# A change to a kernel

A Trainium2 kernel in Tile for eight cores. Each change is traced through the code before it is run; then its result is given, and at the end why.

## The inputs

From the reference program:

~~~python
kernel_name = 'mk_macaron_d1_jaxref_r8_2eb955'
~~~

The reference program's inputs, by name, type and shape, before any split over the cores:

~~~text
L0_attn_x: bfloat16 [4, 1024, 128]
L0_attn_Wq_down: bfloat16 [128, 1024]
L0_attn_Wk_down: bfloat16 [128, 1024]
L0_attn_Wv_down: bfloat16 [128, 1024]
L0_attn_Wq_up_c: bfloat16 [64, 4]
L0_attn_Wq_up_e: bfloat16 [64, 4]
L0_attn_Wk_up_c: bfloat16 [64, 4]
L0_attn_Wk_up_e: bfloat16 [64, 4]
L0_attn_Wv_up: bfloat16 [64, 8]
L0_attn_Wc: bfloat16 [128, 128]
L0_ffn_gate_w: bfloat16 [8, 128]
L0_ffn_gate_b: bfloat16 [8]
L0_ffn_expert_w: bfloat16 [8, 128, 128]
L0_ffn_expert_b: bfloat16 [8, 128]
~~~

## The kernel

This version passes the check below. Lines that stand in the diff are not repeated here, as marked.

~~~python
import numpy as np
import ml_dtypes
import concourse.bass as bass
from concourse import mybir
F32 = mybir.dt.float32
BF = mybir.dt.bfloat16
HF = mybir.dt.float16
ACT = mybir.ActivationFunctionType
ALU = mybir.AluOpType
ENG = mybir.EngineType
# ... lines 11 to 16 stand in the diff
    return {
        "L0_attn_x": (("core_a", "core_b"), None, None),
        "L0_attn_Wq_down": (None, eight),
        "L0_attn_Wk_down": (None, eight),
        "L0_attn_Wv_down": (None, eight),
    }
def _consts():
    p = np.arange(128)
# ... lines 25 to 31 stand in the diff
        perm[2 * np.arange(64) + i, i, 64 + np.arange(64)] = 1.0
# ... lines 33 to 45 stand in the diff
    return out.astype(np.float16)
def kernel(tc, ins, outs):
    nc = tc.nc
    out = outs[0]
    x_in = ins["L0_attn_x"]
    mm = nc.tensor.matmul
    dve, act, pool = nc.vector, nc.scalar, nc.gpsimd
    pid = nc.partition_id(engines=[ENG.SP, ENG.DVE])
    half = pid % 2
    peer = pid // 2 * 2 + (1 - half)
    own_tiles = (half, 3 - half, 4 + half, 7 - half)
    cst_d = nc.inline_tensor(_consts())
# ... lines 58 to 64 stand in the diff
        xall = sb.tile([128, 8, 128], BF, name="xall")
        xv = x_in[0].rearrange("(t p) d -> p t d", p=128)
        cst = sb.tile([128, cst_d.shape[1]], BF, name="cst")
        tab = sb.tile([128, 1026], HF, name="tab")
        gw = sb.tile([8, 128], BF, name="gw")
        gb = sb.tile([128, 8], BF, name="gb")
# ... lines 71 to 116 stand in the diff
        def ln_rstd(mv, rs, a, b):
            act.activation(rs[:, a:b], mv[:, a:b, 1], ACT.Ln, bias=1e-5)
            act.activation(rs[:, a:b], rs[:, a:b], ACT.Exp, scale=-0.5)
        def ln_apply(src, mv, rs, t, xn):
            dve.tensor_scalar(xn, src, mv[:, t, 0:1], rs[:, t : t + 1], ALU.subtract, ALU.mult)
        def gate_logits(gp, xnT):
# ... lines 123 to 171 stand in the diff
        mx1 = sb.tile([128, 4, 8], F32, name="mx1")
        for s in range(4):
            dve.max(mx1[:, s, :], gp1[:, s, :])
        oh1 = sb.tile([128, 4, 8], BF, name="oh1")
        dve.tensor_tensor(oh1[:], gp1[:], mx1[:, :, 1:2].to_broadcast([128, 4, 8]), ALU.is_ge)
        cp1 = ps.tile([128, 8], F32, tag="y1", bufs=1, name="cp1")
        cnt1 = sb.tile([128, 8], F32, name="cnt1")
        R1 = sb.tile([128, 8, 512], BF, name="R1")
        zps = [None] * 4
        def z_mm(i):
            if i % 2 == 0:
                zps[i // 2] = ps.tile([128, 2, 512], F32, tag="s", name="zp")
            mm(zps[i // 2][:, i % 2, :], weT[:, i, :], xnT1[:], start=True, stop=True)
        def z_relu(i, eng):
            z = zps[i // 2][:, i % 2, :]
            if eng is act:
                act.activation(R1[:, i, :], z, ACT.Relu, bias=bias[:, i : i + 1])
            else:
                dve.tensor_scalar(R1[:, i, :], z, bias[:, i : i + 1], 0.0, ALU.add, ALU.max)
        z_mm(0)
        for s in range(4):
# ... lines 193 to 279 stand in the diff
            yield
# ... lines 281 to 325 stand in the diff
            act.activation(P[:], sp[:], ACT.Exp, bias=EXP_SHIFT, scale=SCALE)
            if un[4]:
                dve.tensor_tensor(P[:], P[:], tri[:, None, :].to_broadcast([128, 8, 128]), ALU.mult)
            return P
        def values(un, P):
            q, k, vv, s, diag, both, u = un
            yb, si = s // 2, s % 2
            start = Y[yb] is None
            if start:
                Y[yb] = ps.tile([128, 2, 16, 9], F32, tag=f"y{yb}", bufs=1, name=f"Y{yb}")
            for j in range(8):
                h = 8 * u + j
                o = Y[yb][:, :, h, :] if both else Y[yb][:, si, h, :]
                mm(o, P[:, j, :], vv(h), start=start and j == 0, stop=False, skip_group_check=True)
        x2 = [sb.tile([128, 2, 128], F32, name=f"x2{g}") for g in range(2)]
# ... lines 341 to 401 stand in the diff
                dve.tensor_copy(cnt2[0][:], cp[:])
# ... lines 403 to 413 stand in the diff
        def add(q, k, vv, s, diag=False, both=False):
            for u in range(2):
                units.append((q, k, vv, s, diag, both, u))
# ... lines 417 to 557 stand in the diff
        for g in range(2):
            for r in range(2):
                for i in range(8):
                    mm(
                        f2[g][:, r, :].rearrange("p (j i) -> p i j", i=8)[:, i, :],
                        R2[g][:, i, r::2],
                        cf2[:],
                        start=False,
                        stop=True,
                        skip_group_check=True,
                    )
            if g == 0:
                dve.tensor_copy(fin[:, g], f2[g][:])
            else:
                act.copy(fin[:, g], f2[g][:])
        with tc.collective(replica_groups=GROUPS, shared_outs=[every[0][:], every[1][:]], sems=2) as cc:
            for g in range(2):
                inc = cc.remote_dma_broadcast_einops(
                    every[g][:],
                    fin[:, g].rearrange("p r d -> p (r d)"),
                    remote_sem=cc.sems[g],
                    repeat="R p f -> S p R f",
                )
            for g in range(2):
                cc.wait_inc(cc.sems[g], inc, acquire=[every[g][:]])
        ov = out.rearrange("b (t m r) d -> t m b (r d)", m=64, r=2)
        for g in range(2):
            ev = every[g][:].rearrange("p (b a) f -> a p b f", a=2)
            for a in range(2):
                for si in range(2):
                    tile_i = (a, 3 - a, 4 + a, 7 - a)[2 * g + si]
                    (nc.sync if si == 0 else nc.scalar).dma_start(out=ov[tile_i], in_=ev[a, 64 * si : 64 * si + 64])
~~~

## The check

Each version is built for the chip and then run in the instruction-level simulator with its race detector on. The run must end, and the outputs must be finite and agree with the reference within bounds. A version can fail by a data race, a semaphore race, a deadlock, NaN or inf, wrong values, a read of memory that it has not written, or a refusal by the build. The simulator fills memory that was never written with NaN and refuses most reads of bytes that still belong to an earlier tile. Tile gives a tile its slot at its first write; tiles of one tag take their slots in the order in which the code first writes them, while other ready work may be reordered; a deadlock over slots is found when the kernel is built.

## Change 1, to the kernel above

~~~diff
--- before.py
+++ after.py
@@ -11,6 +11,7 @@
 AX = mybir.AxisListType
 GROUPS = [list(range(8))]
 EXP_SHIFT = -30.0
+L_MIN, L_MAX = 1e-30, 1e30
 SCALE = float(1.0 / np.sqrt(8.0))
 def input_shard_spec():
     eight = ("core_a", "core_b", "hbm")
@@ -25,7 +26,7 @@
     ident = np.eye(128)
     tri = (p[None, :] >= p[:, None]).astype(np.float64)
     fold = (p[:, None] % 16 == np.arange(16)[None, :]).astype(np.float64)
-    hm = ((p[:, None] % 64) // 4 == np.arange(16)[None, :]).astype(np.float64)
+    hm = ((p[:, None] % 32) // 8 == np.arange(4)[None, :]).astype(np.float64)
     emask = np.tile(p[:, None] // 16 == np.arange(8)[None, :], (1, 8)).astype(np.float64)
     perm = np.zeros((128, 2, 192))
     for i in range(2):
@@ -33,13 +34,14 @@
     return np.concatenate([ident, tri, fold, hm, emask, perm.reshape(128, 384)], 1).astype(ml_dtypes.bfloat16)
 def _tables():
     inv = 1.0 / 10000.0 ** (np.arange(0, 4, 2, dtype=np.float32) / 4)
+    rows = np.arange(128)
     out = np.zeros((2, 128, 1026), np.float32)
     for half in range(2):
         pos = np.concatenate([np.arange(128) + 128 * t for t in (half, 3 - half, 4 + half, 7 - half)])
-        ang = pos[None, :].astype(np.float32) * inv[np.arange(128) % 2][:, None]
+        ang = pos[None, :].astype(np.float32) * inv[rows % 2][:, None]
         cs = np.stack([np.cos(ang).reshape(128, 4, 128), np.sin(ang).reshape(128, 4, 128)], 2)
-        cs[64:, :, 0] = 1.0
-        cs[64:, :, 1] = 0.0
+        cs[rows % 8 >= 4, :, 0] = 1.0
+        cs[rows % 8 >= 4, :, 1] = 0.0
         out[half, :, 0:1024] = cs.reshape(128, 1024)
         out[half, :, 1024] = float(half == 1)
         out[half, :, 1025] = float(half == 0)
@@ -58,7 +60,7 @@
     tab_d = nc.inline_tensor(_tables())
     with (
         tc.sbuf_pool(name="sb", bufs=1) as sb,
-        tc.sbuf_pool(name="pp", bufs=5) as pp,
+        tc.sbuf_pool(name="pp", bufs=6) as pp,
         tc.psum_pool(name="ps", bufs=2) as ps,
         tc.manual_schedule(engines={ENG.PE, ENG.DVE, ENG.Activation}),
     ):
@@ -71,46 +73,49 @@
         we = sb.tile([128, 8, 128], BF, name="we")
         bias = sb.tile([128, 128], BF, name="bias")
         wd = sb.tile([128, 3, 128], BF, name="wd")
-        up = sb.tile([64, 2, 3, 4], BF, name="up")
+        up = sb.tile([64, 2, 2, 8], BF, name="up")
         upv = sb.tile([64, 8], BF, name="upv")
         wc = sb.tile([128, 128], BF, name="wc")
         pool.memset(gb[:], 0.0)
         pool.memset(bias[:], 0.0)
-        for q, g in ((nc.sync, 0), (nc.scalar, 1), (nc.sync, 2), (nc.scalar, 3)):
-            q.dma_start(out=xall[:, 2 * g : 2 * g + 2, :], in_=xv[:, 2 * g : 2 * g + 2, :])
-        nc.scalar.dma_start(out=cst[:], in_=cst_d[:])
+        pool.memset(up[:], 0.0)
+        act.preload_act_table_set("natural_log_exp_and_others")
+        for g in range(4):
+            nc.sync.dma_start(out=xall[:, 2 * g : 2 * g + 2, :], in_=xv[:, 2 * g : 2 * g + 2, :])
+        nc.sync.dma_start(out=cst[:], in_=cst_d[:])
         nc.sync.dma_start(out=gw[:], in_=ins["L0_ffn_gate_w"][:])
         nc.sync.dma_start(out=gb[0:1, :], in_=ins["L0_ffn_gate_b"][None, :])
-        nc.sync.dma_start(out=we[:], in_=ins["L0_ffn_expert_w"].rearrange("e (j i) d -> (e j) i d", i=8))
-        nc.sync.dma_start(out=bias[:, 0:8], in_=ins["L0_ffn_expert_b"].rearrange("e (j i) -> (e j) i", i=8))
+        nc.scalar.dma_start(out=we[:], in_=ins["L0_ffn_expert_w"].rearrange("e (j i) d -> (e j) i d", i=8))
+        nc.scalar.dma_start(out=bias[:, 0:8], in_=ins["L0_ffn_expert_b"].rearrange("e (j i) -> (e j) i", i=8))
         for i, w in enumerate(("L0_attn_Wk_down", "L0_attn_Wq_down", "L0_attn_Wv_down")):
             nc.sync.dma_start(out=wd[:, i, :], in_=ins[w][:])
         for a, w in enumerate(("k", "q")):
-            nc.scalar.dma_start(out=up[:, a, 0, :], in_=ins[f"L0_attn_W{w}_up_e"][:])
-            nc.scalar.dma_start(out=up[:, a, 2, :], in_=ins[f"L0_attn_W{w}_up_c"][:])
-        nc.scalar.dma_start(out=upv[:], in_=ins["L0_attn_Wv_up"][:])
+            for b, e in enumerate(("e", "c")):
+                pool.dma_start(out=up[:, a, 0, 4 * b : 4 * b + 4], in_=ins[f"L0_attn_W{w}_up_{e}"][:])
+        pool.dma_start(out=upv[:], in_=ins["L0_attn_Wv_up"][:])
         nc.sync.dma_start(out=tab[:], in_=tab_d[bass.ds(half, 1)].rearrange("o p f -> (o p) f"))
         nc.sync.dma_start(out=wc[:], in_=ins["L0_attn_Wc"][:])
-        act.preload_act_table_set("natural_log_exp_and_others")
         ident = cst[:, 0:128]
         tri = cst[:, 128:256]
         fold = cst[:, 256:272]
-        hm = cst[:, 272:288]
-        emask = cst[:, 288:352]
+        hm = cst[:, 272:276]
+        emask = cst[:, 276:340].rearrange("p (r e) -> p r e", e=8)
         onesb = sb.tile([128, 128], BF, name="onesb")
         pool.memset(onesb[:], 1.0)
+        warm = sb.tile([128, 512], BF, name="warm")
+        dve.memset(warm[:], 0.0)
         identh = sb.tile([128, 128], HF, name="identh")
         pool.tensor_copy(identh[:], ident)
         v = sb.tile([128, 4, 16, 9], BF, name="v")
         pool.memset(v[:], 1.0)
-        wkq = sb.tile([128, 4, 2, 8, 8], HF, name="wkq")
-        pool.memset(wkq[:], 0.0)
         for a in range(2):
-            rot = up[:, a, 1, :].rearrange("p (i t) -> p i t", t=2)
-            se = up[:, a, 0, :].rearrange("p (i t) -> p i t", t=2)
+            rot = up[:, a, 1, 0:4].rearrange("p (i t) -> p i t", t=2)
+            se = up[:, a, 0, 0:4].rearrange("p (i t) -> p i t", t=2)
             pool.tensor_scalar(rot[:, :, 0], se[:, :, 1], -1.0, None, ALU.mult)
             pool.tensor_copy(rot[:, :, 1], se[:, :, 0])
-        def ln_stats(src, mv, t, name):
+        hmask = sb.tile([128, 4, 128], HF, name="hmask")
+        pool.tensor_copy(hmask[:], hm[:, :, None].to_broadcast([128, 4, 128]))
+        def bn(src, mv, t, name):
             st = sb.tile([128, 6], F32, name=f"{name}st{t}")
             dve.bn_stats(st[:], src)
             dve.bn_aggr(mv[:, t, :], st[:])
@@ -123,49 +128,55 @@
             mm(gp, onesb[:], gb[:], start=True, stop=False, skip_group_check=True)
             mm(gp, xnT, gwT[:], start=False, stop=True, skip_group_check=True)
         def send_counts(cnt, name):
-            call = sb.tile([128, 8, 8], F32, name=name + "call")
+            call = sb.tile([128, 8, cnt.shape[-1]], F32, name=name + "call")
             with tc.collective(replica_groups=GROUPS, shared_outs=[call[:]], sems=1) as cc:
                 inc = cc.remote_dma_broadcast_einops(call[:], cnt, remote_sem=cc.sems[0], repeat="R p f -> S p R f")
                 cc.wait_inc(cc.sems[0], inc, acquire=[call[:]])
             return call
         def fold_counts(call, name):
-            junk = sb.tile([128, 64], F32, name=name + "junk")
+            junk = sb.tile([128, 8, 8], F32, name=name + "junk")
             tot = sb.tile([128, 1], F32, name=name + "tot")
             dve.scalar_tensor_tensor(
-                junk[:], call[:].rearrange("p r e -> p (r e)"), 0.5 / 8192.0, emask, ALU.mult, ALU.mult, accum_out=tot[:]
+                junk[:], call[:, :, 0:8], 0.5 / 8192.0, emask, ALU.mult, ALU.mult, accum_out=tot[:]
             )
             cf = sb.tile([128, 16], BF, name=name + "cf")
             dve.tensor_scalar(cf[:], fold, tot[:], None, ALU.mult)
             return cf
+        wps = ps.tile([128, 512], F32, tag="s", name="wps")
+        for _ in range(12):
+            mm(wps[:], warm[:, 0:128], warm[:], start=True, stop=True)
         xs = sb.tile([128, 4, 128], BF, name="xs")
         mv1 = sb.tile([128, 4, 2], F32, name="mv1")
         rs1 = sb.tile([128, 4], F32, name="rs1")
         xn1 = sb.tile([128, 4, 128], HF, name="xn1")
         xnT1 = sb.tile([128, 512], HF, name="xnT1")
         gwT = sb.tile([128, 8], HF, name="gwT")
+        weT = sb.tile([128, 8, 128], BF, name="weT")
+        st1 = [sb.tile([128, 6], F32, name=f"l1st{s}") for s in range(4)]
+        for p in range(2):
+            for s in (2 * p, 2 * p + 1):
+                dve.tensor_copy(xs[:, s : s + 1, :], xall[:, bass.ds(own_tiles[s], 1), :])
+            for s in (2 * p, 2 * p + 1):
+                dve.bn_stats(st1[s][:], xs[:, s, :])
+            for s in (2 * p, 2 * p + 1):
+                dve.bn_aggr(mv1[:, s, :], st1[s][:])
+            ln_rstd(mv1, rs1, 2 * p, 2 * p + 2)
         tg = ps.tile([128, 8], BF, tag="sc", name="tg")
         nc.tensor.transpose(tg[:], gw[:], ident[0:8, 0:8])
-        for s in range(4):
-            dve.tensor_copy(xs[:, s : s + 1, :], xall[:, bass.ds(own_tiles[s], 1), :])
-            ln_stats(xs[:, s, :], mv1, s, "l1")
-            if s % 2 == 1:
-                ln_rstd(mv1, rs1, s - 1, s + 1)
         tq1 = [ps.tile([128, 2, 128], HF, tag=f"y{h}", bufs=1, name=f"tq1{h}") for h in range(2)]
         for s in range(4):
             ln_apply(xs[:, s, :], mv1, rs1, s, xn1[:, s, :])
+        for s in range(4):
             nc.tensor.transpose(tq1[s // 2][:, s % 2, :], xn1[:, s, :], identh[:])
+        act.copy(xnT1[:, 0:256], tq1[0][:].rearrange("p t d -> p (t d)"))
         dve.tensor_copy(gwT[:], tg[:])
-        for h in range(2):
-            (act.copy if h == 0 else dve.tensor_copy)(
-                xnT1[:, 256 * h : 256 * h + 256], tq1[h][:].rearrange("p t d -> p (t d)")
-            )
-        weT = sb.tile([128, 8, 128], BF, name="weT")
-        tws = []
+        dve.tensor_copy(xnT1[:, 256:512], tq1[1][:].rearrange("p t d -> p (t d)"))
+        tw = []
         for g in range(2):
-            tw = ps.tile([128, 4, 128], BF, tag="sc", name="tw")
+            tw.append(ps.tile([128, 4, 128], BF, tag="sc", name="tw"))
             for i in range(4):
-                nc.tensor.transpose(tw[:, i, :], we[:, 4 * g + i, :], ident)
-            act.copy(weT[:, 4 * g : 4 * g + 4, :], tw[:])
+                nc.tensor.transpose(tw[g][:, i, :], we[:, 4 * g + i, :], ident)
+            act.copy(weT[:, 4 * g : 4 * g + 4, :], tw[g][:])
         gp1 = ps.tile([128, 4, 8], F32, tag="y0", bufs=1, name="gp1")
         for s in range(4):
             gate_logits(gp1[:, s, :], xnT1[:, 128 * s : 128 * s + 128])
@@ -193,87 +204,68 @@
             mm(cp1[:], onesb[:], oh1[:, s, :], start=s == 0, stop=s == 3)
         dve.tensor_copy(cnt1[:], cp1[:])
         call1 = send_counts(cnt1[:], "c1")
+        z_relu(0, act)
         z_mm(1)
         z_mm(2)
         z_mm(3)
-        z_relu(0, act)
         z_relu(1, dve)
-        z_relu(2, act)
-        z_relu(3, dve)
         wdT = sb.tile([64, 3, 2, 128], BF, name="wdT")
         twd = ps.tile([64, 3, 2, 128], BF, tag="sc", name="twd")
         for i in range(3):
             for h in range(2):
                 nc.tensor.transpose(twd[:, i, h, :], wd[:, i, 64 * h : 64 * h + 64], ident)
+        act.copy(wdT[:], twd[:])
         z_mm(4)
         z_mm(5)
-        act.copy(wdT[:], twd[:])
-        pe_ = ps.tile([128, 64], F32, tag="sc", name="pe_")
-        for i in range(3):
-            rhs = up[:, i].rearrange("p g c -> p (g c)") if i < 2 else upv[:]
-            n = 12 if i < 2 else 8
+        pe_ = ps.tile([128, 80], F32, tag="sc", name="pe_")
+        for a in range(2):
+            o = pe_[:, 32 * a : 32 * a + 32].rearrange("p (t h c) -> p h t c", t=2, h=2)
             for h in range(2):
-                a = 24 * i + n * h
-                mm(pe_[:, a : a + n], wdT[:, i, h, :], rhs, start=True, stop=True, skip_group_check=True)
+                mm(o[:, h], wdT[:, a, h, :], up[:, a], start=True, stop=True, skip_group_check=True)
+        for h in range(2):
+            mm(pe_[:, 64 + 8 * h : 72 + 8 * h], wdT[:, 2, h, :], upv[:], start=True, stop=True, skip_group_check=True)
+        z_relu(2, act)
         z_mm(6)
         z_mm(7)
-        weff1 = sb.tile([128, 64], HF, name="weff1")
-        for a in range(2):
-            sl = slice(24 * a, 24 * a + 24)
-            dve.tensor_copy(
-                weff1[:, sl].rearrange("p (g h c) -> p h g c", g=3, h=2),
-                pe_[:, sl].rearrange("p (h g c) -> p h g c", g=3, h=2),
-            )
-        dve.tensor_copy(weff1[:, 48:64], pe_[:, 48:64])
-        weff = sb.tile([128, 8, 64], HF, name="weff")
+        weff1 = sb.tile([128, 80], HF, name="weff1")
+        dve.tensor_copy(weff1[:], pe_[:])
+        weff = sb.tile([128, 8, 80], HF, name="weff")
         with tc.collective(replica_groups=GROUPS, shared_outs=[weff[:]], sems=1) as cc:
             inc = cc.remote_dma_broadcast_einops(weff[:], weff1[:], remote_sem=cc.sems[0], repeat="R p f -> S p R f")
             cc.wait_inc(cc.sems[0], inc, acquire=[weff[:]])
+        z_relu(3, dve)
         z_relu(4, act)
-        z_relu(5, act)
-        z_relu(6, dve)
-        z_relu(7, act)
+        z_relu(5, dve)
+        z_relu(6, act)
+        z_relu(7, dve)
         cf1 = fold_counts(call1, "c1")
-        for src, dst, part in ((0, 0, 0), (2, 0, 1), (1, 2, 0)):
-            pool.tensor_copy(
-                wkq[:, dst : dst + 2, part],
-                weff[:, :, 0:48].rearrange("p r (a g c) -> p g a r c", a=2, g=3)[:, src],
-            )
-        hmask = sb.tile([128, 16, 128], HF, name="hmask")
-        pool.tensor_copy(hmask[:], hm[:, :, None].to_broadcast([128, 16, 128]))
         x1 = sb.tile([128, 4, 128], F32, name="x1")
         mv2 = sb.tile([128, 4, 2], F32, name="mv2")
         rs2 = sb.tile([128, 4], F32, name="rs2")
         xn2 = sb.tile([128, 4, 128], HF, name="xn2")
         xnT2 = sb.tile([128, 4, 128], HF, name="xnT2")
-        kT = sb.tile([128, 512], HF, name="kT")
-        qT = [sb.tile([128, 128], HF, name=f"qT{s}") for s in range(4)]
-        qm = [sb.tile([128, 16, 128], HF, name=f"qm{s}") for s in range(4)]
+        kq = sb.tile([128, 2, 4, 128], HF, name="kq")
+        qm = [sb.tile([128, 4, 128], HF, name=f"qm{s}") for s in range(4)]
         cs = tab[:, 0:1024].rearrange("p (s a t) -> p s a t", s=4, a=2)
-        def mask_queries(eng, dst, src):
-            for u in range(2):
-                eng.tensor_tensor(
-                    dst[:, 8 * u : 8 * u + 8, :],
-                    src[:, None, :].to_broadcast([128, 8, 128]),
-                    hmask[:, 8 * u : 8 * u + 8, :],
-                    ALU.mult,
-                )
-        f1 = ps.tile([128, 4, 128], F32, tag="y1", bufs=1, name="f1")
-        for s in range(4):
+        wkq = sb.tile([128, 4, 8, 16], HF, name="wkq")
+        def mask_queries(dst, src):
+            dve.tensor_tensor(dst[:], src[:, None, :].to_broadcast([128, 4, 128]), hmask[:], ALU.mult)
+        f1 = [
+            ps.tile([128, 1, 128], F32, tag="y0", bufs=1, name="f1a"),
+            ps.tile([128, 3, 128], F32, tag="y1", bufs=1, name="f1b"),
+        ]
+        def combine1(s):
+            o = f1[s > 0][:, max(s - 1, 0), :].rearrange("p (j i) -> p i j", i=8)
             for i in range(8):
-                mm(
-                    f1[:, s, :].rearrange("p (j i) -> p i j", i=8)[:, i, :],
-                    R1[:, i, 128 * s : 128 * s + 128],
-                    cf1[:],
-                    start=True,
-                    stop=True,
-                    skip_group_check=True,
-                )
+                mm(o[:, i, :], R1[:, i, 128 * s : 128 * s + 128], cf1[:], start=True, stop=True, skip_group_check=True)
+        combine1(0)
+        dve.tensor_tensor(x1[:, 0:1, :], xs[:, 0:1, :], f1[0][:], ALU.add)
+        bn(x1[:, 0, :], mv2, 0, "l2")
+        ln_rstd(mv2, rs2, 0, 1)
+        for s in range(1, 4):
+            combine1(s)
+        dve.tensor_copy(wkq[:], weff[:, :, 0:64].rearrange("p r (g x) -> p g r x", g=4))
         def prep(s):
-            dve.tensor_tensor(x1[:, s, :], xs[:, s, :], f1[:, s, :], ALU.add)
-            ln_stats(x1[:, s, :], mv2, s, "l2")
-            ln_rstd(mv2, rs2, s, s + 1)
-            yield
             ln_apply(x1[:, s, :], mv2, rs2, s, xn2[:, s, :])
             tq = ps.tile([128, 128], HF, tag="sc", name="tq2")
             nc.tensor.transpose(tq[:], xn2[:, s, :], identh[:])
@@ -281,45 +273,37 @@
             (act.copy if s == 0 else dve.tensor_copy)(xnT2[:, s, :], tq[:])
             pj = ps.tile([128, 4, 128], F32, tag="sc", name="pj")
             for g in range(4):
-                w = wkq[:, g].rearrange("p t r c -> p (t r c)")
+                w = wkq[:, g].rearrange("p r c -> p (r c)")
                 mm(pj[:, g, :], w, xnT2[:, s, :], start=True, stop=True, skip_group_check=True)
             vp = ps.tile([128, 128], F32, tag="sc", name="vp")
-            mm(vp[:], xnT2[:, s, :], weff[:, :, 48:64], start=True, stop=True)
+            mm(vp[:], xnT2[:, s, :], weff[:, :, 64:80], start=True, stop=True)
             yield
             t4 = sb.tile([128, 2, 2, 128], HF, name=f"t4{s}")
             dve.tensor_tensor(
                 t4[:],
                 pj[:].rearrange("p (a b) t -> p a b t", a=2),
-                cs[:, s, :, None, :].to_broadcast([128, 2, 2, 128]),
+                cs[:, s, None, :, :].to_broadcast([128, 2, 2, 128]),
                 ALU.mult,
             )
-            sl = slice(128 * s, 128 * s + 128)
-            dve.tensor_tensor(qT[s][:], t4[:, 0, 1, :], t4[:, 1, 1, :], ALU.add)
-            dve.tensor_tensor(kT[:, sl], t4[:, 0, 0, :], t4[:, 1, 0, :], ALU.add)
+            dve.tensor_tensor(kq[:, :, s, :], t4[:, :, 0, :], t4[:, :, 1, :], ALU.add)
+            mask_queries(qm[s], kq[:, 1, s, :])
             vdst, vsrc = v[:, s, :, 0:8], vp[:].rearrange("p (h c) -> p h c", c=8)
             (act.copy if s == 0 else dve.tensor_copy)(vdst, vsrc)
-            if s >= 2:
-                mask_queries(pool, qm[s], qT[s])
-            yield
-            if s < 2:
-                mask_queries(dve, qm[s], qT[s])
             yield
         Y = [None, None]
         def kt(i):
-            return kT[:, 128 * i : 128 * i + 128]
+            return kq[:, 0, i, :]
         def kpt(i):
-            return kp[:, 128 * i : 128 * i + 128]
+            return kp[i // 2][:, 128 * (i % 2) : 128 * (i % 2) + 128]
+        def score_mm(o, k, q, g):
+            r = slice(32 * g, 32 * g + 32)
+            kw = {"tile_position": (96, 0)} if g == 3 else {}
+            mm(o, k[r], q[r], start=True, stop=True, **kw)
         def scores(un):
             q, k, vv, s, diag, both, u = un
             sp = ps.tile([128, 8, 128], F32, tag="s", name="sp")
             for w in range(2):
-                mm(
-                    sp[:, 4 * w : 4 * w + 4, :],
-                    k(),
-                    q[:, 8 * u + 4 * w : 8 * u + 4 * w + 4, :],
-                    start=True,
-                    stop=True,
-                )
+                score_mm(sp[:, 4 * w : 4 * w + 4, :], k(), q, 2 * u + w)
             return sp
         def expo(un, sp):
             P = pp.tile([128, 8, 128], BF, name="P")
@@ -341,61 +325,85 @@
         mv3 = sb.tile([128, 4, 2], F32, name="mv3")
         rs3 = sb.tile([128, 4], F32, name="rs3")
         R2 = [sb.tile([128, 8, 256], BF, name=f"R2{g}") for g in range(2)]
-        cnt2 = [sb.tile([128, 8], F32, name=f"cnt2{s}") for s in range(4)]
+        cnt2 = [sb.tile([128, 9], F32, name=f"cnt2{s}") for s in range(4)]
+        f2 = [None, None]
+        def residual(g, si):
+            if f2[g] is None:
+                f2[g] = ps.tile([128, 2, 128], F32, tag=f"y{g}", bufs=1, name=f"f2{g}")
+            for r in range(2):
+                mm(
+                    f2[g][:, r, :],
+                    permf[:, r, 64 - 64 * si : 192 - 64 * si],
+                    x2[g][:, si, :],
+                    start=(r == 0 and si == 0),
+                    stop=False,
+                    skip_group_check=True,
+                )
         def tail(s):
             g, si = s // 2, s % 2
             last = s == 3
+            l = sb.tile([128, 16], F32, name=f"l{s}")
             rec = sb.tile([128, 16], F32, name=f"rec{s}")
             dve.reciprocal(rec[:], Y[g][:, si, :, 8])
             yn = sb.tile([128, 16, 8], BF, name=f"yn{s}")
             dve.tensor_tensor(yn[:], Y[g][:, si, :, 0:8], rec[:, :, None].to_broadcast([128, 16, 8]), ALU.mult)
-            yield
+            dve.tensor_copy(l[:], Y[g][:, si, :, 8])
             ty = ps.tile([128, 128], BF, tag="sc", name="ty")
             nc.tensor.transpose(ty[:], yn[:].rearrange("p h c -> p (h c)"), ident)
             yield
             yT = sb.tile([128, 128], BF, name=f"yT{s}")
             dve.tensor_copy(yT[:], ty[:])
-            yield
             ap = ps.tile([128, 128], F32, tag="sc", name="ap")
             mm(ap[:], yT[:], wc[:], start=True, stop=True)
             yield
             dve.tensor_tensor(x2[g][:, si, :], x1[:, s, :], ap[:], ALU.add)
-            ln_stats(x2[g][:, si, :], mv3, s, "l3")
+            bn(x2[g][:, si, :], mv3, s, "l3")
             yield
             ln_rstd(mv3, rs3, s, s + 1)
+            cl = sb.tile([128, 16], F32, name=f"cl{s}")
+            okc = sb.tile([128, 1], F32, name=f"okc{s}")
+            oh = sb.tile([128, 9], BF, name=f"oh3{s}")
+            dve.tensor_scalar(cl[:], l[:], L_MIN, L_MAX, ALU.max, ALU.min)
+            dve.scalar_tensor_tensor(cl[:], cl[:], 1.0, l[:], ALU.mult, ALU.is_equal, accum_out=okc[:])
+            if last:
+                residual(0, 0)
+                residual(0, 1)
+                residual(1, 0)
+                residual(1, 1)
             yield
             xn = sb.tile([128, 128], HF, name=f"xn3{s}")
             ln_apply(x2[g][:, si, :], mv3, rs3, s, xn[:])
-            yield
+            dve.tensor_copy(oh[:, 8:9], okc[:])
             tq = ps.tile([128, 128], HF, tag="sc", name="tq3")
             nc.tensor.transpose(tq[:], xn[:], identh[:])
             yield
             xnT = sb.tile([128, 128], HF, name=f"xnT3{s}")
             dve.tensor_copy(xnT[:], tq[:])
-            yield
             gp = ps.tile([128, 8], F32, tag="sc", name="gp3")
             gate_logits(gp[:], xnT[:])
-            zp = [None, None]
-            def z(i2):
-                zp[i2] = ps.tile([128, 4, 128], F32, tag="sc", name="zp3")
+            def z(zp, i2):
                 for k in range(4):
                     i = 4 * i2 + k
-                    mm(zp[i2][:, k, :], biasT[:], bsel[:, i, :], start=True, stop=False, skip_group_check=True)
-                    mm(zp[i2][:, k, :], weT[:, i, :], xnT[:], start=False, stop=True, skip_group_check=True)
-            def relu(i2):
+                    mm(zp[:, k, :], biasT[:], bsel[:, i, :], start=True, stop=False, skip_group_check=True)
+                    mm(zp[:, k, :], weT[:, i, :], xnT[:], start=False, stop=True, skip_group_check=True)
+            def relu(zp, i2, eng):
                 dst = R2[g][:, 4 * i2 : 4 * i2 + 4, 128 * si : 128 * si + 128]
-                if last and i2 == 0:
-                    act.activation(dst, zp[i2][:], ACT.Relu)
+                if eng is act:
+                    act.activation(dst, zp, ACT.Relu)
                 else:
-                    dve.tensor_scalar(dst, zp[i2][:], 0.0, None, ALU.max)
-            z(0)
-            yield
+                    dve.tensor_scalar(dst, zp, 0.0, None, ALU.max)
+            def zt():
+                return ps.tile([128, 4, 128], F32, tag="s" if last else "sc", name="zp3")
+            z0 = zt()
+            z(z0, 0)
+            if not last:
+                yield
             mx = sb.tile([128, 8], F32, name=f"mx3{s}")
             dve.max(mx[:], gp[:])
-            oh = sb.tile([128, 8], BF, name=f"oh3{s}")
-            dve.tensor_scalar(oh[:], gp[:], mx[:, 1:2], None, ALU.is_ge)
-            yield
-            cp = ps.tile([128, 8], F32, tag="sc", name="cp3")
+            dve.tensor_scalar(oh[:, 0:8], gp[:], mx[:, 1:2], None, ALU.is_ge)
+            if not last:
+                relu(z0[:], 0, dve)
+            cp = ps.tile([128, 9], F32, tag="sc", name="cp3")
             mm(cp[:], onesb[:], oh[:], start=True, stop=True)
             yield
             if s == 0:
@@ -403,11 +411,12 @@
             else:
                 dve.tensor_tensor(cnt2[s][:], cnt2[s - 1][:], cp[:], ALU.add)
             yield "counted"
-            relu(0)
-            yield
-            z(1)
-            yield
-            relu(1)
+            z1 = zt()
+            if last:
+                relu(z0[:], 0, act)
+            z(z1, 1)
+            yield
+            relu(z1[:], 1, dve)
             yield
         kvx = {}
         units = []
@@ -417,141 +426,125 @@
         def own(s, k):
             add(qm[s], lambda: kt(k), lambda h: v[:, k, h], s, diag=k == s)
         def other(s, k):
-            add(qm[s], lambda: kpt(k), lambda h: kvx["v"][:, k, h], s)
+            add(qm[s], lambda: kpt(k), lambda h: vpr[k // 2][:, k % 2, h], s)
         def cross(i):
-            add(kvx["q", i], lambda: kvx["k", i][:], lambda h: kvx["v", i][:, h], 2 * i, both=True)
-        for i in range(2):
-            kvx["q", i] = sb.tile([128, 16, 128], HF, name=f"qx{i}")
-        for s, k in ((0, 0), (1, 0), (1, 1), (2, 0), (2, 1), (2, 2), (3, 0), (3, 1)):
+            add(qx[i], lambda: kx[i], lambda h: vx[i][:, h], 2 * i, both=True)
+        qx = [sb.tile([128, 4, 128], HF, name=f"qx{i}") for i in range(2)]
+        kx = [sb.tile([128, 128], HF, name=f"kx{i}") for i in range(2)]
+        vx = [sb.tile([128, 16, 2, 9], BF, name=f"vx{i}") for i in range(2)]
+        kp = [sb.tile([128, 256], HF, name=f"kp{i}") for i in range(2)]
+        vpr = [sb.tile([128, 2, 16, 9], BF, name=f"vpr{i}") for i in range(2)]
+        allk = [sb.tile([128, 8, 256], HF, name=f"allk{i}") for i in range(2)]
+        allv = [sb.tile([128, 8, 288], BF, name=f"allv{i}") for i in range(2)]
+        selB = tab[:, 1024:1025]
+        selA = tab[:, 1025:1026]
+        for s, k in ((0, 0), (1, 0), (1, 1), (2, 0), (2, 1), (2, 2), (3, 0), (3, 1), (3, 2)):
             own(s, k)
         cross(0)
         other(1, 0)
-        cross(1)
         other(2, 0)
         other(2, 1)
-        own(3, 2)
+        cross(1)
         own(3, 3)
         for k in range(3):
             other(3, k)
-        selB = tab[:, 1024:1025]
-        selA = tab[:, 1025:1026]
-        kp = sb.tile([128, 512], HF, name="kp")
-        vpr = sb.tile([128, 4, 16, 9], BF, name="vpr")
-        kvx["v"] = vpr
-        allk = sb.tile([128, 8, 512], HF, name="allk")
-        allv = sb.tile([128, 8, 576], BF, name="allv")
-        def exchange_kv():
-            with tc.collective(replica_groups=GROUPS, shared_outs=[allk[:], allv[:]], sems=1) as cc:
-                i1 = cc.remote_dma_broadcast_einops(allk[:], kT[:], remote_sem=cc.sems[0], repeat="R p f -> S p R f")
+        def exchange_kv(i):
+            with tc.collective(replica_groups=GROUPS, shared_outs=[allk[i][:], allv[i][:]], sems=1) as cc:
+                i1 = cc.remote_dma_broadcast_einops(
+                    allk[i][:],
+                    kq[:, 0, 2 * i : 2 * i + 2, :].rearrange("p s t -> p (s t)"),
+                    remote_sem=cc.sems[0],
+                    repeat="R p f -> S p R f",
+                )
                 i2 = cc.remote_dma_broadcast_einops(
-                    allv[:], v[:].rearrange("p t h c -> p (t h c)"), remote_sem=cc.sems[0], repeat="R p f -> S p R f"
+                    allv[i][:],
+                    v[:, 2 * i : 2 * i + 2].rearrange("p t h c -> p (t h c)"),
+                    remote_sem=cc.sems[0],
+                    repeat="R p f -> S p R f",
                 )
-                cc.wait_inc(cc.sems[0], i1 + i2, acquire=[allk[:], allv[:]])
-            for i in range(2):
-                qs = sb.tile([128, 128], HF, name=f"qs{i}")
-                dve.tensor_scalar(qs[:], qT[2 * i + 1][:], selA, None, ALU.mult)
-                dve.scalar_tensor_tensor(qs[:], qT[2 * i][:], selB, qs[:], ALU.mult, ALU.add)
-                mask_queries(pool, kvx["q", i], qs)
-        def peer_kv():
-            dve.tensor_copy(kp[:], allk[:, bass.ds(peer, 1), :].rearrange("p o f -> p (o f)"))
+                cc.wait_inc(cc.sems[0], i1 + i2, acquire=[allk[i][:], allv[i][:]])
+        def cross_q(i):
+            dve.tensor_scalar(qx[i][:], qm[2 * i + 1][:], selA, None, ALU.mult)
+            dve.scalar_tensor_tensor(qx[i][:], qm[2 * i][:], selB, qx[i][:], ALU.mult, ALU.add)
+        def peer_kv(i):
+            dve.tensor_copy(kp[i][:], allk[i][:, bass.ds(peer, 1), :].rearrange("p o f -> p (o f)"))
             dve.tensor_copy(
-                vpr[:].rearrange("p t h c -> p (t h c)"), allv[:, bass.ds(peer, 1), :].rearrange("p o f -> p (o f)")
+                vpr[i][:].rearrange("p t h c -> p (t h c)"),
+                allv[i][:, bass.ds(peer, 1), :].rearrange("p o f -> p (o f)"),
             )
-            for i in range(2):
-                k_ = sb.tile([128, 128], HF, name=f"kx{i}")
-                dve.tensor_scalar(k_[:], kp[:, 256 * i + 128 : 256 * i + 256], selA, None, ALU.mult)
-                dve.scalar_tensor_tensor(k_[:], kp[:, 256 * i : 256 * i + 128], selB, k_[:], ALU.mult, ALU.add)
-                v_ = sb.tile([128, 16, 2, 9], BF, name=f"vx{i}")
-                dve.tensor_scalar(v_[:, :, 0, :], vpr[:, 2 * i], selB, None, ALU.mult)
-                dve.tensor_scalar(v_[:, :, 1, :], vpr[:, 2 * i + 1], selA, None, ALU.mult)
-                kvx["k", i] = k_
-                kvx["v", i] = v_
+            dve.tensor_scalar(kx[i][:], kp[i][:, 128:256], selA, None, ALU.mult)
+            dve.scalar_tensor_tensor(kx[i][:], kp[i][:, 0:128], selB, kx[i][:], ALU.mult, ALU.add)
+            dve.tensor_scalar(vx[i][:, :, 0, :], vpr[i][:, 0], selB, None, ALU.mult)
+            dve.tensor_scalar(vx[i][:, :, 1, :], vpr[i][:, 1], selA, None, ALU.mult)
         biasT = sb.tile([128, 128], BF, name="biasT")
         bsel = sb.tile([128, 8, 128], BF, name="bsel")
         permf = sb.tile([128, 2, 192], F32, name="permf")
+        pool.tensor_copy(bsel[:], ident[:, 0:8, None].to_broadcast([128, 8, 128]))
+        pool.tensor_copy(permf[:].rearrange("p i m -> p (i m)"), cst[:, 340:724])
+        def bias_operand():
+            tb = ps.tile([128, 128], BF, tag="sc", name="tb")
+            nc.tensor.transpose(tb[:], bias[:], ident)
+            dve.tensor_copy(biasT[:], tb[:])
         gens = [prep(s) for s in range(4)]
-        def step(g, n=1):
-            for _ in range(n):
-                if next(gens[g], "end") == "end":
-                    return True
-            return False
-        step(0)
-        step(1)
-        step(0)
-        step(0)
-        step(1)
-        step(0)
-        step(0)
+        next(gens[0])
+        dve.tensor_tensor(x1[:, 1:4, :], xs[:, 1:4, :], f1[1][:], ALU.add)
+        for s in range(1, 4):
+            bn(x1[:, s, :], mv2, s, "l2")
+        next(gens[0])
+        next(gens[0])
+        ln_rstd(mv2, rs2, 1, 4)
+        next(gens[1])
         LAG = 2
         n = len(units)
         sps, Ps = {}, {}
         tails = []
-        prep_need = {1: 1, 2: 4, 3: 10}
-        order = [1, 2, 3]
-        done = {0}
-        exchanged = False
-        for u in range(min(2, n)):
+        side = {
+            0: [lambda: next(gens[1]), lambda: next(gens[1])],
+            1: [lambda: next(gens[2])],
+            2: [lambda: next(gens[2]), lambda: exchange_kv(0)],
+            3: [lambda: next(gens[2])],
+            4: [lambda: next(gens[3])],
+            5: [lambda: next(gens[3])],
+            6: [lambda: next(gens[3]), lambda: exchange_kv(1)],
+            8: [bias_operand],
+            9: [lambda: cross_q(0)],
+            10: [lambda: cross_q(1)],
+            13: [lambda: peer_kv(0)],
+            18: [lambda: peer_kv(1)],
+        }
+        ends = {21: (0, 1), 27: (2,)}
+        for u in range(2):
             sps[u] = scores(units[u])
         for u in range(n):
             Ps[u] = expo(units[u], sps.pop(u))
-            budget = 3
-            while order and budget:
-                s = order[0]
-                if step(s):
-                    done.add(order.pop(0))
-                budget -= 1
-            if not order and not exchanged:
-                exchange_kv()
-                exchanged = True
-                tb = ps.tile([128, 128], BF, tag="sc", name="tb")
-                nc.tensor.transpose(tb[:], bias[:], ident)
-                dve.tensor_copy(biasT[:], tb[:])
-                pool.tensor_copy(bsel[:], ident[:, 0:8, None].to_broadcast([128, 8, 128]))
-                pool.tensor_copy(permf[:].rearrange("p i m -> p (i m)"), cst[:, 352:736])
-            if u == 13:
-                peer_kv()
+            early = u in (0,)
+            if early:
+                for f in side.get(u, ()):
+                    f()
             if u + 2 < n:
-                nxt = units[u + 2]
-                if nxt[3] in order:
-                    while order and nxt[3] in order:
-                        if step(order[0]):
-                            done.add(order.pop(0))
-                sps[u + 2] = scores(nxt)
+                sps[u + 2] = scores(units[u + 2])
             if u - LAG >= 0:
                 values(units[u - LAG], Ps.pop(u - LAG))
-            if tails:
-                if next(tails[0], "end") == "end":
-                    tails.pop(0)
-            if u - LAG == 19:
-                tails += [tail(0), tail(1)]
-            if u - LAG == 25:
-                tails += [tail(2)]
+            if not early:
+                for f in side.get(u, ()):
+                    f()
+            for _ in range(2):
+                for t in list(tails):
+                    if next(t, "end") == "end":
+                        tails.remove(t)
+            if u - LAG in ends:
+                tails += [tail(s) for s in ends[u - LAG]]
         for u in range(n - LAG, n):
             values(units[u], Ps.pop(u))
-        while tails:
-            if next(tails[0], "end") == "end":
-                tails.pop(0)
-        f2 = [None, None]
-        def residual(g):
-            f2[g] = ps.tile([128, 2, 128], F32, tag=f"y{g}", bufs=1, name=f"f2{g}")
-            for r in range(2):
-                for si in range(2):
-                    mm(
-                        f2[g][:, r, :],
-                        permf[:, r, 64 - 64 * si : 192 - 64 * si],
-                        x2[g][:, si, :],
-                        start=(r == 0 and si == 0),
-                        stop=False,
-                        skip_group_check=True,
-                    )
+        for t in tails:
+            for _ in t:
+                pass
         t3 = tail(3)
         while next(t3) != "counted":
             pass
         call2 = send_counts(cnt2[3][:], "c2")
         for _ in t3:
             pass
-        residual(0)
-        residual(1)
         cf2 = fold_counts(call2, "c2")
         fin = sb.tile([128, 2, 2, 128], BF, name="fin")
         every = [sb.tile([128, 8, 256], BF, name=f"every{g}") for g in range(2)]
~~~

### Trace

1. Hunks in order.
 - Constants: `L_MIN/L_MAX`; `hm` shrinks from 16 to 4 columns; the cos/sin rows are re-laid by `rows % 8`; `pp` goes to 6.
 - Loads: `up` becomes [64,2,2,8] with a memset; queues move, some to Pool; `warm` is new.
 - First block: `wps` (tag s), the LN1 order, `tw` (sc), the relu order, `pe_` of 80 columns, `weff` of 80.
 - `wkq` moves to DVE; `f1` is split over y0/y1; `kq` is [128,2,4,128] and `qm` becomes [128,4,128].
 - Scores use 32-row operands with `tile_position`.
 - Tail: `l`, `cl`, `okc`, a 9-column count; `residual` moves inside; z of the last tail uses tag s.
 - The exchange is split in two; `side` and `ends` replace the budget; tails 0 and 1 interleave.

2. Constants. The columns are 128+128+16+4+64+384 = 724. `fold` is 256:272, `hm` 272:276, `emask` 276:340, and `permf` copies 340:724, which is 2*192 columns. All agree.

3. Weight layout: do the heads stay together? `up[:, a]` is [64,2,8]: t=0 holds e then c, t=1 holds rot then zeros. `pool.memset(up[:], 0.0)` writes the zeros before the DMAs and the rot writes, and Tile orders overlapping writes. `pe_` view `"p (t h c) -> p h t c"` gives o[:, h] as [128,2,8], matching the operand. Columns 0..31 are k, 32..63 q, 64..79 v, so `weff1` copies 80 written columns. `"p r (g x) -> p g r x"` puts partition r*16+h*8+c, that is 8*head+c, into group g=2a+t. Table rows with `rows % 8 >= 4` get cos 1 and sin 0, which are exactly the c components. `cs[:, s, None, :, :]` multiplies t=0 by cos and t=1 by sin. The inverse frequency index p%2 equals c%2, as in the old layout. The layout closes.

4. Scores. Unit half u, w reads rows 32g..32g+31 with g=2u+w: heads 4g..4g+3. `hm` selects j = (p%32)//8, so output block j is head 4g+j, and `values` uses h=8u+j over eight blocks. For u=1, w=1: g=3, rows 96..127, heads 12..15. The tile position (96,0) matches the operand start, with output at partition 0. Can two row tiles meet in one bank? Per the Trainium skill's PSUM page, different row tiles must not write one bank at once. `sp` is 4 KiB: w=0 takes 2 KiB, bank one; w=1 takes bank two. The two live units have separate slots, and reuse waits on the `Exp` that reads the tile. No collision.

5. Tag s at the z block. `wps` takes slot 0 and is never read, so it releases after its last matmul; `zps[0]` takes slot 1, `zps[1]` slot 0. `z_mm(4)` needs relus 0 and 1, both earlier. `z_mm(6)` needs `zps[1]` released, but `z_relu(3, dve)` is written after it. Cycle? DVE before relu 3 has `weff1`, which needs the `pe_` matmuls, and those precede `z_mm(6)` on PE. `wdT` on Activation depends on `twd`, also earlier, and relu 2 reads z_mm(2). The collective reads only `weff1`, and relu 3 reads nothing from it. PE waits on DVE and DVE does not wait on that PE instruction. No cycle.

6. Tags y0/y1. y0: tq1[0], gp1, f1a, Y[0], f2[0]; y1: tq1[1], cp1, f1b, Y[1], f2[1]. f1a is read by the first x1 add, f1b by the add after `next(gens[0])`; Y[0] is first written at u=2, Y[1] at u=8 (unit 6). Both later.

7. Prep. Each generator yields three times and is advanced three times: gens[0] before the loop, gens[1] once before and twice at u=0, gens[2] at 1,2,3, gens[3] at 4,5,6. No StopIteration. The sc slots: `tq2` after `twd`, `pj` after `pe_`, `vp` after the `xnT2` copy. Each earlier reader is already written. Unit 2 scores at u=0 need qm[1]; u=0 is early, so they exist. Unit 6 scores at u=4 need qm[2], done at u=3. Unit 12 at u=10 needs qm[3], done at 6.

8. Exchange. `exchange_kv(0)` at u=2 reads kq and v slots 0,1, finished at u=0; `exchange_kv(1)` at u=6 follows prep(3). There are 18 own units first (0..17); cross(0) is 18,19, scored from u=16, with qx0 at 9 and kx0 at 13. other(1,0) is 20,21; other(2,*) 22..25; cross(1) 26,27, scored from u=24, with kx1 at 18. own(3,3) is 28,29 and other(3,*) 30..35, so n=36. Each collective has its own semaphore and waits i1+i2 before acquiring both buffers. Every write precedes its first read.

9. Tails. Unit 21 is the last on Y[0]; unit 27 the last on si=0 of Y[1]. Both `ends` are right. Tails 0 and 1 step together with two sc slots. Does this lock? After both tq3 writes, A copies tq_A and gp_A takes that slot; z0_A needs tq_B released. That reader is B's `xnT` copy, next on DVE and independent of z0_A. gp_B then needs gp_A read; DVE goes straight on to mx_A, oh_A and relu z0_A, since u=27 has no diagonal multiply and no side job. Those need only earlier PE work. cp_A needs a slot of gp_B or z0_B, freed by mx_B, oh_B and relu z0_B, none of which needs cp_A. cp_B and z1 follow likewise. Releases lie later in the text but on another engine; no cycle. Both finish at u=29; tail 2 runs alone from u=30.

10. Last tail. z0 and z1 take the two s slots, free after the last `Exp`. f2[1] needs Y[1] released; `rec`, `yn` and `l` have all read it. `residual` starts only at r=0, si=0, which clears the bank's bits; by the skill's PSUM page the later non-start matmuls overwrite clear columns, then add. x2[1][:,1] is written in the segment before.

11. Counts. oh[:,8:9] is written by the `okc` copy and 0:8 by is_ge, before the 9-column matmul. `call` takes 9 columns and `fold_counts` reads 0:8 against `emask` [128,8,8]; column 8 has no printed reader. Space: `qm` and `qx` fall from 4 KiB to 1 KiB each, so it shrinks.

12. Weighing. No certain fault appears. The riskiest places are the slot waits of steps 5 and 9, closed by `z_relu(3, dve)` and by B's `dve.tensor_copy(xnT[:], tq[:])` not depending on the stalled PE work. The explicit tile position is next. The forecast is a pass.

Verdict before the run: it passes the check (chance of passing: 77 in 100).

### Result

The version passed the check.

## Why change 1 passed

A near version deadlocked:

~~~text
concourse.bass_interp.DeadlockException: Deadlock detected!
Tile cp3_939 (needed by I-940, InstMatmult from kernel.py::405) is waiting for a slot of tag 'sc' of pool 'ps' (bufs=2); all of that tag's slots are held by zp3_900, zp3_914.
If the tiles on a line above must be live at the same time, raise bufs= for their tag or give some of them another tag.
Core 0, ins I-945, InstMatmult from kernel.py::405 deadlocked waiting for instruction I-940, InstMatmult from kernel.py::405 to start in instruction I-945
Core 0, ins I-946, InstTensorCopy from kernel.py::408 deadlocked waiting for instruction I-940, InstMatmult from kernel.py::405 to complete in instruction I-946
[cut]
~~~

From that version to this one:

~~~diff
--- before.py
+++ after.py
@@ -402,4 +402,6 @@
             dve.max(mx[:], gp[:])
             dve.tensor_scalar(oh[:, 0:8], gp[:], mx[:, 1:2], None, ALU.is_ge)
+            if not last:
+                relu(z0[:], 0, dve)
             cp = ps.tile([128, 9], F32, tag="sc", name="cp3")
             mm(cp[:], onesb[:], oh[:], start=True, stop=True)
@@ -411,5 +413,6 @@
             yield "counted"
             z1 = zt()
-            relu(z0[:], 0, act if last else dve)
+            if last:
+                relu(z0[:], 0, act)
             z(z1, 1)
             yield
~~~

The easiest place to break is the two `sc` slots while tail 0 (A) and tail 1 (B) advance together. Under `manual_schedule`, PE and DVE keep the order in which the code writes their work.

First writes of tag `sc` run gp_A, z0_A, gp_B, z0_B, cp_A. Both z0 tiles are therefore placed before cp_A. In this version `relu(z0[:], 0, dve)` stands before `cp`. It needs only z0_A, so DVE frees that slot before it reaches any read of cp_A. B's relu frees z0_B in the same way, and cp_A finds a slot.

The near version had that relu after `yield "counted"`. DVE reached `dve.tensor_copy(cnt2[0][:], cp[:])` first. That copy waits for cp_A, cp_A waits for a slot, and both slots are held by z0 tiles whose relus stand behind the copy.

The message says the same: `cp3_939` waits, the slots are held by `zp3_900` and `zp3_914`, and the copy I-946 waits for I-940. The deciding rule, a slot held until its tile's last access, here the relu's read, with two slots for tag `sc`, agrees with the message. In the last tail, `"s" if last else "sc"` keeps z0 out of this tag, so its relu may stay after the yield.

The trace in hindsight. The forecast was right. Step 9 decided it: it ran the two tails against two `sc` slots, listed relu z0 before cp on DVE, and found that cp_A's slot is freed by work that does not need cp_A. That is the cycle the near version ran into. 

The recounts agree: 36 units, last uses 21 and 27, tails 0 and 1 exhausted at u=29, 724 constant columns. The pass settles, for build and simulator, the slot waits of steps 5 and 9 and the `tile_position` doubt of step 12. A run on a chip is not run. Step 12 named B's `xnT` copy as the closing line for step 9; the relu placed before `cp`, also in step 9, closes the wait that the near version met.

To carry over. When two generators that share a two-slot tag are interleaved, list the tag's first writes across both, and check that each tile's last reader is issued before any instruction on that engine that waits for a later tile of the tag.
